# Cross-attention layer with residual, then a recurrent time-mix and channel-mix layer

A Trainium2 kernel in raw Bass, and a series of changes to it. Each change is traced through the code, then its result is given.

`layer0` walks 32 samples as 16 pairs, with four head pairs per sample, and loads two samples ahead on the sync queue. The tensor engine forms `qq` and `z` items in `banks[6]` and `banks[7]`, scores in `banks[0]` to `banks[3]`, transposed probabilities in `banks[4]`, and sums eight heads per sample in `banks[5]`. The scalar engine copies items and takes exponentials, the vector engine takes maxima, reciprocals and PSUM copies and adds the residual, and the gpsimd engine normalises probabilities, rounds `xn` and splits the contexts into a rounded and a remaining part. Counting semaphores such as `pT_ready`, `turned_ready` and `qq_ready` order the engines, with one count per head, item or sample. `layer1` then walks four groups of eight samples through layer norms, projections, a scan along time and the channel mix, and stores `xh`.

## The inputs

The reference program's inputs, by name, type and shape:

~~~text
x: float32 [32, 64, 256]
ctx_2048: float32 [32, 64, 256]
L0_xattn_gamma: float32 [64]
L0_xattn_beta: float32 [64]
L0_xattn_Wq: float32 [512, 64]
L0_xattn_bq: float32 [512]
L0_xattn_Wkv: float32 [1024, 64]
L0_xattn_bkv: float32 [1024]
L0_xattn_Wo: float32 [64, 512]
L0_xattn_bo: float32 [64]
L1_xattn_ln1_w: float32 [256]
L1_xattn_ln1_b: float32 [256]
L1_xattn_ln2_w: float32 [256]
L1_xattn_ln2_b: float32 [256]
L1_xattn_maa_x: float32 [256]
L1_xattn_maa_w: float32 [256]
L1_xattn_maa_k: float32 [256]
L1_xattn_maa_v: float32 [256]
L1_xattn_maa_r: float32 [256]
L1_xattn_maa_g: float32 [256]
L1_xattn_maa_w1: float32 [256, 160]
L1_xattn_maa_w2: float32 [5, 32, 256]
L1_xattn_time_decay: float32 [256]
L1_xattn_decay_w1: float32 [256, 64]
L1_xattn_decay_w2: float32 [64, 256]
L1_xattn_faaaa: float32 [32, 8, 1]
L1_xattn_Wr: float32 [256, 256]
L1_xattn_Wk: float32 [256, 256]
L1_xattn_Wv: float32 [256, 256]
L1_xattn_Wg: float32 [256, 256]
L1_xattn_Wo: float32 [256, 256]
L1_xattn_gn_w: float32 [256]
L1_xattn_gn_b: float32 [256]
L1_xattn_fmaa_k: float32 [256]
L1_xattn_fmaa_r: float32 [256]
L1_xattn_fWk: float32 [256, 256]
L1_xattn_fWr: float32 [256, 256]
L1_xattn_fWv: float32 [256, 256]
~~~

## The kernel

This version passes the check below. Parts that the changes do not touch are left out, as marked.

~~~python
import numpy as np
import concourse.bass as bass
from concourse import mybir
from concourse.alu_op_type import AluOpType as ALU
from contextlib import ExitStack
FP32 = mybir.dt.float32
FR = mybir.dt.float32r
ACT = mybir.ActivationFunctionType
B, L, C = 32, 64, 256
P = 128
PAIRS = B // 2
CC = 64
HP = 4
UNITS = 2 * HP
QT = C // P
VW = CC + 1
G = 8
GROUPS = B // G
GT = G * L
TT = GT // P
CT = C // P
HS = 8
MAA = 5
MD = 32
DD = 64
EPS = 1e-5
VECTORS = ["ln1_w", "ln1_b", "ln2_w", "ln2_b", "maa_x", "maa_w", "maa_k", "maa_v", "maa_r", "maa_g",
           "time_decay", "faaaa", "gn_w", "gn_b", "fmaa_k", "fmaa_r"]
SQUARES = ["Wr", "Wk", "Wv", "Wg", "Wo", "fWk", "fWr", "fWv"]
FIELDS0 = [("wqn", HP * P), ("wkn", HP * P), ("wvn", HP * P), ("bqz", HP * P), ("wo", HP * CC), ("bv", HP),
           ("gamma", 1), ("beta", 1), ("bo", 1), ("is_hi", 1), ("is_lo", 1), ("mean64", P), ("pick", 2 * P)]
FIELDS = [*[(n, CT) for n in VECTORS],
# ... lines 33 to 41 left out
OFF, WIDTH = offsets(FIELDS)
OFF0, WIDTH0 = offsets(FIELDS0)
def build(nc, x, xs, ctxs, params, params0, shift, state, out):
    es = ExitStack()
    with es:
        def sb(name, shape):
            return es.enter_context(nc.sbuf_tensor(name, shape, FP32))
        def sem(name):
            return es.enter_context(nc.semaphore(name))
        params_sb = sb("params_sb", [P, WIDTH])
        def par(name, *dims):
            at, width = OFF[name]
            v = params_sb[:, at:at + width]
            if len(dims) == 2:
                v = v.rearrange("p (a b) -> p a b", a=dims[0])
            return v
        banks = [es.enter_context(nc.psum_tensor(f"bank{b}", [P, 512], FP32)) for b in range(8)]
        X = sb("X", [P, PAIRS, C])
# ... lines 60 to 65 left out
def buffers(build_layer):
    def run(nc, *args):
        with ExitStack() as es:
            build_layer(nc, lambda name, shape, dtype=FP32: es.enter_context(nc.sbuf_tensor(name, shape, dtype)),
                        *args)
    return run
@buffers
def layer0(nc, sb, sem, ident, banks, X, shift_sb, state_sb, eps, params_sb, x, xs, ctxs, params, params0, shift,
           state):
    p0 = sb("params0_sb", [P, WIDTH0])
    def par0(name, *dims):
        at, width = OFF0[name]
        t = p0[:, at:at + width]
        return t.rearrange("p (a b) -> p a b", a=dims[0]) if dims else t
# ... lines 80 to 83 left out
    H = 2 * HP
# ... lines 85 to 98 left out
    w2 = sb("w2", [P, H, P], FR)
    wz = sb("wz", [P, H, CC], FR)
    xd = [sb(f"xd{s}", [P, C]) for s in range(2)]
    cd = [sb(f"cd{s}", [P, C]) for s in range(2)]
    xn = sb("xn", [P, C])
    x1 = [sb(f"x1_{s}", [P, C], FR) for s in range(2)]
    x2 = [sb(f"x2_{s}", [P, C], FR) for s in range(2)]
    c1 = [sb(f"c1_{s}", [P, C], FR) for s in range(2)]
    c2 = [sb(f"c2_{s}", [P, C], FR) for s in range(2)]
    qq = sb("qq", [P, 4, 2, C], FR)
    z = [sb(f"z{s}", [P, QT, H * CC]) for s in range(2)]
    probs = sb("probs", [P, 2, 2, QT, C])
    neg_max = sb("neg_max", [P, 2, 4])
    sums = sb("sums", [P, 2, 4])
    recip = sb("recip", [P, 2, 4])
    pT = sb("pT", [P, 2, QT, C])
    o = sb("o", [P, QT, P])
    scores = [[banks[0], banks[1]], [banks[2], banks[3]]]
    turned = banks[4]
    acc = [banks[5][:, s * P:(s + 1) * P].rearrange("p (q c) -> p q c", q=QT) for s in range(2)]
    out_T = banks[5][:, 2 * P:4 * P]
    misc = [banks[6], banks[7]]
    def z_half(parity):
        return banks[4 + parity][:, 0:HP * CC].rearrange("p (h c) -> p h c", h=HP)
    loaded = sem("loaded")
    loaded_params = sem("loaded_params")
    state_loaded = sem("state_loaded")
    sample_loaded = [sem("sample_loaded0"), sem("sample_loaded1")]
    stats_done = sem("stats_done")
    gn_means = sem("gn_means")
    gn_offsets = sem("gn_offsets")
    gn_vars = sem("gn_vars")
    gn_log = sem("gn_log")
    gn_rstd = sem("gn_rstd")
    gn_affine = sem("gn_affine")
    eps_set = sem("eps_set")
    ones_set = sem("ones_set")
    folded = sem("folded")
# ... lines 137 to 144 left out
    max_ready = sem("max_ready")
    probs_ready = sem("probs_ready")
    recip_ready = sem("recip_ready")
    norm_ready = sem("norm_ready")
    turned_ready = sem("turned_ready")
    pT_ready = sem("pT_ready")
    pool_went = sem("pool_went")
    qq_full = sem("qq_full")
    qq_hi = sem("qq_hi")
    qq_ready = sem("qq_ready")
    z_full = sem("z_full")
    z_ready = sem("z_ready")
    acc_ready = sem("acc_ready")
    o_ready = sem("o_ready")
    out_ready = sem("out_ready")
    ITEMS = {0: [("qq", 0)], 1: [("qq", 1), ("z", 0)], 2: [("qq", 2), ("z", 1)], 3: [("qq", 3)]}
    TURN = {("qq", 0): 0, ("qq", 1): 1, ("z", 0): 2, ("qq", 2): 3, ("z", 1): 4, ("qq", 3): 5}
    def bank_of(item):
        return misc[TURN[item] % 2]
    U = HP
    LAST = U * B
    with nc.Block() as block:
        @block.sync
        def _(sp):
            for q in range(4):
                sl = slice(q * PAIRS // 4, (q + 1) * PAIRS // 4)
                sp.dma_start(X[:, sl, :], x[:, sl, :]).then_inc(loaded, 16)
            def load(n, par):
                for half in range(2):
                    rows = slice(CC * half, CC * half + CC)
                    sp.dma_start(xd[par][rows, :], xs[bass.ds(n, 1), :, :]).then_inc(sample_loaded[par], 16)
                    sp.dma_start(cd[par][rows, :], ctxs[bass.ds(n, 1), :, :]).then_inc(sample_loaded[par], 16)
            load(0, 0)
            load(1, 1)
            sp.dma_start(shift_sb[:, :, :, :], shift).then_inc(state_loaded, 16)
            sp.dma_start(state_sb[:, :, :, :], state).then_inc(state_loaded, 16)
            with sp.Fori(0, PAIRS - 1) as i:
                for par in range(2):
                    sp.wait_ge(prepared, 2 * i + (par + 1))
                    sp.wait_ge(xn_ready, 2 * i + (par + 1))
                    load(2 * i + par + 2, par)
            sp.wait_ge(state_loaded, 32)
        @block.gpsimd
        def _(pool):
            def wait_apart(semaphore, value):
                pool.wait_ge(semaphore, value)
                pool.sem_inc(pool_went, 1)
            def prepare(n, par, loads):
                wait_apart(sample_loaded[par], 64 * loads)
                nc.gpsimd.tensor_scalar(c1[par][:, :], cd[par][:, :], 1.0, 0.0, ALU.mult, ALU.add)\
                    .then_inc(rounded, 1)
                pool.wait_ge(rounded, n + 1)
                nc.gpsimd.tensor_tensor(c2[par][:, :], cd[par][:, :], c1[par][:, :].bitcast(FP32), ALU.subtract)\
                    .then_inc(prepared, 1)
                wait_apart(xn_ready, n + 1)
                nc.gpsimd.tensor_scalar(x1[par][:, :], xn[:, :], 1.0, 0.0, ALU.mult, ALU.add).then_inc(x_hi, 1)
            def normalise(g, u):
                s = u % 2
                wait_apart(recip_ready, g + 1)
                for h in range(2):
                    for q in range(QT):
                        n = 2 * h + q
                        row = probs[:, s, h, q, :]
                        nc.gpsimd.tensor_scalar(row, row, recip[:, s, n:n + 1], 1.0, ALU.mult, ALU.mult)\
                            .then_inc(norm_ready, 1)
            prepare(0, 0, 1)
            prepare(1, 1, 1)
            normalise(0, 0)
            def body(i, last):
                for s in range(2):
                    for v in range(U):
                        g = 2 * U * i + (U * s + v)
                        if not last or U * s + v + 1 < 2 * U:
                            normalise(g + 1, v + 1)
                        if v == 2 and not last:
                            prepare(2 * i + (s + 2), s, i + 2)
            with pool.Fori(0, PAIRS - 1) as i:
                body(i, False)
            body(PAIRS - 1, True)
        @block.vector
        def _(dve):
            def shape3(bank):
                return bank[:, :].rearrange("p (a n) -> p a n", a=2)
            dve.sem_inc(pT_ready, 1)
            nc.vector.memset(eps[:, :], EPS).then_inc(eps_set, 1)
            for s in range(2):
                nc.vector.memset(x2[s][CC:P, :].bitcast(FP32), 0.0).then_inc(ones_set, 1)
                dve.wait_ge(ones_set, 2 * s + 1)
                nc.vector.memset(x2[s][CC:CC + 2, :].bitcast(FP32), 1.0).then_inc(ones_set, 1)
            dve.wait_ge(loaded, 16 * 4)
            for p in range(PAIRS):
# ... lines 236 to 239 left out
            mean, var = moments[:, :, 0], moments[:, :, 1]
            dve.wait_ge(stats_done, 2 * PAIRS)
            dve.wait_ge(gn_means, 1)
            nc.vector.tensor_tensor(offset[:, :], mean, misc[0][:, 0:PAIRS], ALU.subtract).then_inc(gn_offsets, 1)
            dve.wait_ge(gn_offsets, 1)
            nc.vector.tensor_tensor(spread[:, :], offset[:, :], offset[:, :], ALU.mult).then_inc(gn_offsets, 1)
            dve.wait_ge(gn_offsets, 2)
            nc.vector.tensor_tensor(spread[:, :], spread[:, :], var, ALU.add).then_inc(gn_offsets, 1)
            dve.wait_ge(gn_rstd, 1)
            nc.vector.tensor_scalar(gn_scale[:, :], rstd[:, :], par0("gamma"), None, ALU.mult).then_inc(gn_affine, 1)
# ... lines 250 to 256 left out
            def affine(n, par, loads):
                dve.wait_ge(sample_loaded[par], 64 * loads)
                nc.vector.tensor_scalar(xn[:, :], xd[par][:, :], gn_scale[:, bass.ds(n, 1)],
                                        gn_shift[:, bass.ds(n, 1)], ALU.mult, ALU.add).then_inc(xn_ready, 1)
            def lower_part(n, par):
                dve.wait_ge(x_hi, n + 1)
                nc.vector.tensor_tensor(x2[par][0:CC, :], xn[0:CC, :], x1[par][0:CC, :].bitcast(FP32), ALU.subtract)\
                    .then_inc(x_parts, 1)
                dve.wait_ge(x_parts, n + 1)
            affine(0, 0, 1)
            dve.wait_ge(folded, 1)
            for b in range(2):
                nc.vector.tensor_scalar(wtmp[:, b::2, :], banks[b][:, :].rearrange("p (h n) -> p h n", h=HP),
                                        0.125, None, ALU.mult).then_inc(split, 1)
                nc.vector.tensor_scalar(btmp[:, b::2, :], banks[2 + b][:, :].rearrange("p (h n) -> p h n", h=HP),
                                        0.125, None, ALU.mult).then_inc(split, 1)
                nc.vector.tensor_copy(wz[:, b::2, :], z_half(b)).then_inc(split, 1)
            dve.wait_ge(split, 6)
            nc.vector.tensor_copy(w1[:, :, :], wtmp[:, :, :]).then_inc(split, 1)
# ... lines 276 to 279 left out
            dve.wait_ge(split, 10)
            nc.vector.tensor_copy(w2[0:CC, :, :], wtmp[0:CC, :, :]).then_inc(split, 1)
            nc.vector.tensor_tensor(w1[CC:P, :, :], wtmp[CC:P, :, :], w1[CC:P, :, :].bitcast(FP32), ALU.subtract)\
                .then_inc(split, 1)
# ... lines 284 to 288 left out
            nc.vector.scalar_tensor_tensor(w2[CC:P, :, :], bres[CC:P, :, :], is_lo[CC:P, :], btmp[CC:P, :, :],
                                           ALU.mult, ALU.add).then_inc(split, 1)
            nc.vector.tensor_tensor(out_bias[:, :], par0("bo"), banks[7][:, 0:1], ALU.add).then_inc(split, 1)
            dve.wait_ge(split, 16)
            dve.sem_inc(weights_ready, 1)
            lower_part(0, 0)
            affine(1, 1, 1)
            def row_max(g, u):
                s = u % 2
                dve.wait_ge(scores_ready, g + 1)
                for h in range(2):
                    ins = nc.vector.tensor_reduce(neg_max[:, s, 2 * h:2 * h + 2], shape3(scores[s][h]),
                                                  mybir.AxisListType.X, ALU.max, negate=True)
                ins.then_inc(max_ready, 1)
            def invert_sums(g, u):
                s = u % 2
                dve.wait_ge(probs_ready, 4 * g + 4)
                nc.vector.reciprocal(recip[:, s, :], sums[:, s, :]).then_inc(recip_ready, 1)
            def copy_pT(g, h):
                dve.wait_ge(turned_ready, 2 * g + (h + 1))
                nc.vector.tensor_copy(pT[:, h, :, :], shape3(turned)).then_inc(pT_ready, 1)
            def take_lo(n, v):
                dve.wait_ge(qq_hi, U * n + (v + 1))
                bank = bank_of(("qq", v))
                slot = qq[CC:P, v, :, :]
                nc.vector.tensor_tensor(slot, shape3(bank)[CC:P], slot.bitcast(FP32), ALU.subtract)\
                    .then_inc(qq_ready, 1)
            for v in range(U):
                take_lo(0, v)
            lower_part(1, 1)
            row_max(0, 0)
            row_max(1, 1)
            invert_sums(0, 0)
            def body(i, last):
                for s in range(2):
                    m = 2 * i + s
                    for v in range(U):
                        g = 2 * U * i + (U * s + v)
                        left = 2 * U - (U * s + v) if last else 2 * U
                        if left > 1:
                            invert_sums(g + 1, v + 1)
                        copy_pT(g, 0)
                        if left > 2:
                            row_max(g + 2, v)
                        copy_pT(g, 1)
                        if not (last and s == 1):
                            take_lo(m + 1, v)
                        if v == 2 and not last:
                            affine(m + 2, s, i + 2)
                        if v == 3 and not last:
                            lower_part(m + 2, s)
                    dve.wait_ge(acc_ready, m + 1)
                    nc.vector.tensor_copy(o[:, :, s * CC:(s + 1) * CC], acc[s]).then_inc(o_ready, 1)
                dve.wait_ge(out_ready, i + 1)
                xi = X[:, bass.ds(i, 1), :].rearrange("p a n -> p (a n)")
                nc.vector.scalar_tensor_tensor(xi, out_T, out_bias[:, 0:1], xi, ALU.add, ALU.add)
            with dve.Fori(0, PAIRS - 1) as i:
                body(i, False)
            body(PAIRS - 1, True)
        @block.scalar
        def _(act):
            act.dma_start(p0[:, :], params0).then_inc(loaded_params, 16)
            act.dma_start(params_sb[:, :], params).then_inc(loaded_params, 16)
            act.wait_ge(eps_set, 1)
            act.wait_ge(gn_vars, 1)
            nc.scalar.activation(rstd[:, :], misc[0][:, 2 * B:3 * B], ACT.Ln, bias=eps[:, 0:1]).then_inc(gn_log, 1)
            act.wait_ge(gn_log, 1)
            nc.scalar.activation(rstd[:, :], rstd[:, :], ACT.Exp, scale=-0.5).then_inc(gn_rstd, 1)
            def exps(g, u):
                s = u % 2
                act.wait_ge(max_ready, g + 1)
                for h in range(2):
                    if h == 1 and not isinstance(g, int) or h == 1 and g >= 2:
                        act.wait_ge(turned_ready, 2 * (g - 1))
                    for q in range(QT):
                        n = 2 * h + q
                        nc.scalar.activation(probs[:, s, h, q, :], scores[s][h][:, q * C:(q + 1) * C], ACT.Exp,
                                             bias=neg_max[:, s, n:n + 1], accum_out=sums[:, s, n:n + 1])\
                            .then_inc(probs_ready, 1)
            def take(n, par, item):
                kind, v = item
                bank = bank_of(item)
                if kind == "qq":
                    act.wait_ge(qq_full, U * n + (v + 1))
                    nc.scalar.copy(qq[:, v, :, :], bank[:, :].rearrange("p (a n) -> p a n", a=2)).then_inc(qq_hi, 1)
                else:
                    act.wait_ge(z_full, QT * n + (v + 1))
                    nc.scalar.copy(z[par][:, v, :], bank[:, :]).then_inc(z_ready, 1)
            for v in range(U):
                for item in ITEMS[v]:
                    take(0, 0, item)
            exps(0, 0)
            exps(1, 1)
            def body(i, last):
                for s in range(2):
                    for v in range(U):
                        g = 2 * U * i + (U * s + v)
                        if not last or U * s + v + 2 < 2 * U:
                            exps(g + 2, v)
                        if not (last and s == 1):
                            for item in ITEMS[v]:
                                take(2 * i + (s + 1), 1 - s, item)
            with act.Fori(0, PAIRS - 1) as i:
                body(i, False)
            body(PAIRS - 1, True)
        @block.tensor
        def _(pe):
            pe.wait_ge(loaded_params, 32)
            for h in range(H):
                hp, rows = h // 2, slice(CC * (h % 2), CC * (h % 2) + CC)
                cols = slice(hp * P, hp * P + P)
                nc.tensor.matmul(banks[h % 2][:, cols], wqn[rows, hp, :], wkn[rows, hp, :], start=True, stop=True)
                nc.tensor.matmul(banks[2 + h % 2][:, cols], bqz[rows, hp, :], wkn[rows, hp, :], start=True, stop=True)
                nc.tensor.matmul(z_half(h % 2)[:, hp, :], wvn[rows, hp, :], wo[rows, hp, :],
                                 start=True, stop=True)
            for smp in range(2):
                for hp in range(HP):
                    ins = nc.tensor.matmul(banks[7][CC * smp:CC * smp + CC, 0:1], wo[:, hp, :], bv[:, hp:hp + 1],
                                           start=hp == 0, stop=hp == HP - 1)
            ins.then_inc(folded, 1)
            pe.wait_ge(stats_done, 2 * PAIRS)
            by_sample = [misc[0][:, (1 + k) * B:(2 + k) * B].rearrange("p (i s) -> p i s", s=2) for k in range(2)]
            nc.tensor.matmul(misc[0][:, 0:PAIRS], par0("mean64"), moments[:, :, 0], start=True, stop=True)
            for s in range(2):
                ins = nc.tensor.matmul(by_sample[0][:, :, s], pick[:, s, :], moments[:, :, 0], start=True, stop=True)
            ins.then_inc(gn_means, 1)
            pe.wait_ge(gn_offsets, 3)
            for s in range(2):
                ins = nc.tensor.matmul(by_sample[1][:, :, s], pick[:, s, :], spread[:, :], start=True, stop=True)
            ins.then_inc(gn_vars, 1)
            def product(n, par, item):
                kind, v = item
                bank = bank_of(item)
                first = isinstance(n, int) and n == 0
                if item == ("qq", 0) and not first:
                    pe.wait_ge(z_ready, QT * (n - 1) + 2)
                if item == ("qq", 1) and not first:
                    pe.wait_ge(qq_ready, U * (n - 1) + 4)
                if item == ("z", 0):
                    pe.wait_ge(qq_ready, U * n + 1)
                if item == ("qq", 2):
                    pe.wait_ge(qq_ready, U * n + 2)
                if item == ("z", 1):
                    pe.wait_ge(z_ready, QT * n + 1)
                if item == ("qq", 3):
                    pe.wait_ge(qq_ready, U * n + 3)
                if v == 0:
                    pe.wait_ge(prepared, n + 1)
                    pe.wait_ge(x_parts, n + 1)
                if kind == "qq":
                    for h in range(2):
                        out = bank[:, h * C:(h + 1) * C]
                        nc.tensor.matmul(out, w1[:, 2 * v + h, :], x1[par][:, :], start=True, stop=False)
                        ins = nc.tensor.matmul(out, w2[:, 2 * v + h, :], x2[par][:, :], start=False, stop=True)
                    ins.then_inc(qq_full, 1)
                else:
                    cols = slice(v * P, (v + 1) * P)
                    nc.tensor.matmul(bank[:, :], c1[par][:, cols], wz[:, :, :], start=True, stop=False)
                    nc.tensor.matmul(bank[:, :], c2[par][:, cols], wz[:, :, :], start=False, stop=True)\
                        .then_inc(z_full, 1)
            def score(g, par, v):
                pe.wait_ge(qq_ready, g + 1)
                if not isinstance(g, int) or g >= 2:
                    pe.wait_ge(probs_ready, 4 * (g - 1))
                for h in range(2):
                    for q in range(QT):
                        out = scores[v % 2][h][:, q * C:(q + 1) * C]
                        w = qq[:, v, h, q * P:(q + 1) * P]
                        nc.tensor.matmul(out, w, c1[par][:, :], start=True, stop=False)
                        ins = nc.tensor.matmul(out, w, c2[par][:, :], start=False, stop=True)
                ins.then_inc(scores_ready, 1)
            def turn(g, v, h):
                pe.wait_ge(norm_ready, 4 * g + (2 * h + 2))
                pe.wait_ge(pT_ready, 2 * g + (h + 1))
                for k in range(QT):
                    for q in range(QT):
                        ins = nc.tensor.transpose(turned[:, k * C + q * P:k * C + q * P + P],
                                                  probs[:, v % 2, h, q, k * P:(k + 1) * P], ident)
                ins.then_inc(turned_ready, 1)
            def attend(g, s, v, h):
                pe.wait_ge(pT_ready, 2 * g + (h + 2))
                for k in range(QT):
                    for q in range(QT):
                        head = 2 * v + h
                        ins = nc.tensor.matmul(acc[s][:, q, :], pT[:, h, k, q * P:(q + 1) * P],
                                               z[s][:, k, head * CC:(head + 1) * CC],
                                               start=head == 0 and k == 0 and q == 0,
                                               stop=head == H - 1 and k == QT - 1, skip_group_check=True)
                return ins
            pe.wait_ge(weights_ready, 1)
            for v in range(U):
                for item in ITEMS[v]:
                    product(0, 0, item)
            score(0, 0, 0)
            score(1, 0, 1)
            def body(i, last):
                for s in range(2):
                    m = 2 * i + s
                    for v in range(U):
                        g = 2 * U * i + (U * s + v)
                        turn(g, v, 0)
                        if not last or U * s + v + 2 < 2 * U:
                            score(g + 2, s if v < 2 else 1 - s, (v + 2) % U)
                        turn(g, v, 1)
                        if v == 0:
                            pe.wait_ge(z_ready, 2 * QT * i + QT * (s + 1))
                        attend(g, s, v, 0)
                        if v < U - 1 and not (last and s == 1):
                            for item in ITEMS[v]:
                                product(m + 1, 1 - s, item)
                        ins = attend(g, s, v, 1)
                        if v == U - 1:
                            ins.then_inc(acc_ready, 1)
                            if not (last and s == 1):
                                for item in ITEMS[v]:
                                    product(m + 1, 1 - s, item)
                pe.wait_ge(o_ready, 2 * i + 2)
                for q in range(QT):
                    ins = nc.tensor.transpose(out_T[:, q * P:(q + 1) * P], o[:, q, :], ident)
                ins.then_inc(out_ready, 1)
            with pe.Fori(0, PAIRS - 1) as i:
                body(i, False)
            body(PAIRS - 1, True)
@buffers
def layer1(nc, sb, sem, par, banks, X, shift_sb, state_sb, eps, out):
    ident, ones8, mean8 = par("ident"), par("ones8"), par("mean8")
    spread, gather = par("spread", HS, P), par("gather", HS, P)
    maa_w1, maa_w2, maa_w2g = par("maa_w1", CT, MAA * MD), par("maa_w2"), par("maa_w2g")
    decay_w1, decay_w2 = par("decay_w1", CT, DD), par("decay_w2")
    W = {n: par(n, CT, C) for n in SQUARES}
    vec = {n: par(n) for n in VECTORS}
    stat = sb("stat", [P, TT, 6])
    mom = sb("mom", [P, TT, 2])
    rstd = sb("rstd", [P, TT])
    xh = sb("xh", [P, TT, C])
    xa = sb("xa", [P, CT, G, L + 1])
    sx = sb("sx", [P, CT, GT])
    xx = sb("xx", [P, CT, GT])
# ... lines 527 to 536 left out
    RING = 4
# ... lines 538 to 548 left out
    S = {n: sem("l1_" + n) for n in names}
    def grouped(t):
        return t.rearrange("p (b l) -> p b l", b=G)
    PROJ = [("dec1", 0), ("k", 0), ("k", 1), ("dec2", 0), ("dec2", 1), ("r", 0), ("r", 1), ("v", 0), ("v", 1),
            ("g", 0), ("g", 1)]
    NP = len(PROJ)
    NE = NP - 2
    MIX = [(j, c) for j in (0, 1, 3, 2, 4) for c in range(CT)]
    SRC = {"dec1": 0, "k": 1, "v": 2, "r": 3, "g": 4}
    STEPS = [(c, t) for c in range(CT) for t in range(HS)]
    NS = len(STEPS)
    with nc.Block() as block:
        @block.sync
        def _(sp):
            sp.sem_inc(S["group_free"], 1)
            with sp.Fori(0, GROUPS) as i:
                sp.wait_ge(S["out"], TT // 2 * (i + 1))
                sp.dma_start(out[:, bass.ds(i * TT, TT), :], xh[:, :, :]).then_inc(S["stored"], 16)
                sp.wait_ge(S["stored"], 16 * (i + 1))
                sp.sem_inc(S["group_free"], 1)
        @block.gpsimd
        def _(pool):
            ins = nc.gpsimd.memset(wd[:, :, :, 0:1], 0.0)
            with pool.Fori(0, GROUPS) as i:
                def col0(which, n):
                    for c in range(CT):
                        ins = nc.gpsimd.tensor_copy(xa[:, c, :, 0], shift_sb[:, which, c, bass.ds(i * G, G)])
                        ins.then_inc(S["col0"], 1)
                def diff(n):
                    for c in range(CT):
                        pool.wait_ge(S["xa"], 2 * CT * i + n * CT + c + 1)
                        if c == 0:
                            pool.wait_ge(S["col0"], 2 * CT * i + (n + 1) * CT)
                        nc.gpsimd.tensor_tensor(grouped(sx[:, c, :]), xa[:, c, :, 0:L], xa[:, c, :, 1:L + 1],
                                                ALU.subtract).then_inc(S["sx"], 1)
                pool.wait_ge(S["group_free"], i + 1)
                col0(1, 0)
                diff(0)
                for n, (j, c) in enumerate(MIX):
                    pool.wait_ge(S["mixt"], len(MIX) * i + n + 1)
                    nc.gpsimd.tensor_tensor(grouped(xj[j][:, c, :]), grouped(xj[j][:, c, :]), xa[:, c, :, 1:L + 1],
                                            ALU.add).then_inc(S["xj"], 1)
                for n, (c, t) in enumerate(STEPS):
                    if n < RING:
                        nc.gpsimd.tensor_copy(a[:, n % RING, :, 0], state_sb[:, c, t, bass.ds(i * G, G)])\
                            .then_inc(S["a0"], 1)
                if True:
                    for n, (c, t) in enumerate(STEPS):
                        m = n % RING
                        pool.wait_ge(S["s"], NS * i + n + 1)
                        if n + RING < NS:
                            cn, tn = STEPS[n + RING]
                            nc.gpsimd.tensor_copy(a[:, m, :, 0], state_sb[:, cn, tn, bass.ds(i * G, G)])\
                                .then_inc(S["a0"], 1)
                        pool.wait_ge(S["evac"], NE * i + 7)
                        if n >= RING:
                            pool.wait_ge(S["y"], NS * i + (n - RING + 1))
                        nc.gpsimd.tensor_tensor(rs[:, m, :], r[:, c, :], s[:, m, :], ALU.mult).then_inc(S["rs"], 1)
                pool.wait_ge(S["x2"], 2 * (i + 1))
                col0(0, 1)
                diff(1)
                for c in range(CT):
                    pool.wait_ge(S["kr"], CT * i + c + 1)
                    nc.gpsimd.tensor_tensor(xj[2][:, c, :], we[:, c, :], we[:, c, :], ALU.mult).then_inc(S["kq"], 1)
                for b in range(2):
                    pool.wait_ge(S["fm"], 2 * i + b + 1)
                    nc.gpsimd.tensor_tensor(xh[:, 2 * b:2 * b + 2, :], yd[:, b, :].rearrange("p (a n) -> p a n", a=2),
                                            x2[:, 2 * b:2 * b + 2, :], ALU.add).then_inc(S["out"], 1)
        @block.vector
        def _(dve):
            with dve.Fori(0, GROUPS) as i:
# ... lines 620 to 632 left out
                for c in range(CT):
                    dve.wait_ge(S["sx"], 2 * CT * i + c + 1)
                    nc.vector.scalar_tensor_tensor(grouped(xx[:, c, :]), grouped(sx[:, c, :]),
                                                   vec["maa_x"][:, c:c + 1], xa[:, c, :, 1:L + 1],
                                                   ALU.mult, ALU.add).then_inc(S["xx"], 1)
                maa = ["maa_w", "maa_k", "maa_v", "maa_r", "maa_g"]
                for n, (j, c) in enumerate(MIX):
                    dve.wait_ge(S["mix"], len(MIX) * i + n + 1)
                    nc.vector.scalar_tensor_tensor(xj[j][:, c, :], banks[4 + n % 4][:, :], vec[maa[j]][:, c:c + 1],
                                                   sx[:, c, :], ALU.add, ALU.mult).then_inc(S["mixt"], 1)
                for c in range(CT):
                    dve.wait_ge(S["evac"], NE * i + 6 + c)
                    nc.vector.scalar_tensor_tensor(ruk[:, c, :], k[:, c, :], vec["faaaa"][:, c:c + 1], r[:, c, :],
                                                   ALU.mult, ALU.mult).then_inc(S["ruk"], 1)
                def gates():
                    for c in range(CT):
                        dve.wait_ge(S["sig"], CT * i + c + 1)
                        nc.vector.tensor_tensor(g[:, c, :], banks[(9 + c) % 4][:, :], g[:, c, :], ALU.mult)\
                            .then_inc(S["gate"], 1)
                gates()
                dve.wait_ge(S["wdec"], CT * (i + 1))
                for n, (c, t) in enumerate(STEPS):
# ... lines 655 to 662 left out
                    nc.vector.tensor_tensor_scan(s[:, m, :], wd[:, c, :, :].rearrange("p b l -> p (b l)"),
                                                 a[:, m, :, :].rearrange("p b l -> p (b l)"), 0.0,
                                                 ALU.mult, ALU.add).then_inc(S["s"], 1)
                for c in range(CT):
                    dve.wait_ge(S["q"], CT * i + c + 1)
                    nc.vector.tensor_tensor(yd[:, c, :], banks[2 + c][:, :], v1[:, c, :], ALU.mult).then_inc(S["qv"], 1)
                for c in range(CT):
                    dve.wait_ge(S["qv"], CT * i + c + 1)
                    dve.wait_ge(S["y"], NS * i + (c + 1) * HS)
                    nc.vector.tensor_tensor(yc[:, c, :], banks[c][:, :], yd[:, c, :], ALU.add).then_inc(S["yc"], 1)
                for c in range(CT):
                    dve.wait_ge(S["gm"], CT * i + c + 1)
# ... lines 675 to 679 left out
                for c in range(CT):
                    dve.wait_ge(S["n1"], CT * i + c + 1)
                    nc.vector.tensor_scalar(yd[:, c, :], yd[:, c, :], vec["gn_w"][:, c:c + 1], vec["gn_b"][:, c:c + 1],
                                            ALU.mult, ALU.add).then_inc(S["n2"], 1)
                for c in range(CT):
                    dve.wait_ge(S["n2"], CT * i + c + 1)
                    nc.vector.tensor_tensor(yc[:, c, :], yd[:, c, :], g[:, c, :], ALU.mult).then_inc(S["yg"], 1)
                for b in range(2):
                    dve.wait_ge(S["o"], 2 * i + b + 1)
                    nc.vector.tensor_tensor(x2[:, 2 * b:2 * b + 2, :], banks[4 + b][:, :].rearrange("p (a n) -> p a n", a=2),
                                            X[:, bass.ds(i * TT + 2 * b, 2), :], ALU.add).then_inc(S["x2"], 1)
                dve.wait_ge(S["x2"], 2 * (i + 1))
                layernorm(1, lambda j: x2[:, j, :])
                for c in range(CT):
                    dve.wait_ge(S["sx"], 2 * CT * i + CT + c + 1)
                    for which, (name, done) in enumerate((("fmaa_k", "fk"), ("fmaa_r", "fr"))):
                        nc.vector.scalar_tensor_tensor(grouped(xj[which][:, c, :]), grouped(sx[:, c, :]),
                                                       vec[name][:, c:c + 1], xa[:, c, :, 1:L + 1],
                                                       ALU.mult, ALU.add).then_inc(S[done], 1)
                for b in range(2):
                    dve.wait_ge(S["f"], 2 * i + b + 1)
# ... lines 701 to 704 left out
        def _(act):
            with act.Fori(0, GROUPS) as i:
                act.wait_ge(S["group_free"], i + 1)
                def rstds(n):
                    act.wait_ge(S["mo"], 2 * TT * i + (n + 1) * TT)
                    nc.scalar.activation(rstd[:, :], mom[:, :, 1], ACT.Ln, bias=eps[:, 0:1]).then_inc(S["lg"], 1)
                    act.wait_ge(S["lg"], 2 * i + n + 1)
                    nc.scalar.activation(rstd[:, :], rstd[:, :], ACT.Exp, scale=-0.5).then_inc(S["rs_"], 1)
                def affine(n, w, b, bank):
                    for c in range(CT):
                        act.wait_ge(S["xT"], 2 * CT * i + n * CT + c + 1)
                        nc.scalar.activation(xa[:, c, :, 1:L + 1], grouped(banks[bank + c][:, :]), ACT.Identity,
                                             scale=vec[w][:, c:c + 1], bias=vec[b][:, c:c + 1]).then_inc(S["xa"], 1)
                rstds(0)
                affine(0, "ln1_w", "ln1_b", 0)
                act.wait_ge(S["low"], 2 * i + 1)
                nc.scalar.activation(low1[:, :], banks[2][:, :], ACT.Tanh).then_inc(S["tanh"], 1)
                act.wait_ge(S["low"], 2 * i + 2)
                nc.scalar.activation(low2[:, :], banks[3][0:MD, :], ACT.Tanh).then_inc(S["tanh"], 1)
                dst = {"k": k, "r": r, "v": v1}
                for n, (name, c) in enumerate(PROJ):
                    act.wait_ge(S["proj"], NP * i + n + 1)
                    bank = banks[n % 4]
                    if name == "dec1":
                        nc.scalar.activation(dh[:, :], bank[0:DD, :], ACT.Tanh).then_inc(S["evac"], 1)
                    elif name == "dec2":
                        nc.scalar.activation(we[:, c, :], bank[:, :], ACT.Exp, bias=vec["time_decay"][:, c:c + 1])\
                            .then_inc(S["evac"], 1)
                        act.wait_ge(S["evac"], NE * i + n + 1)
                        nc.scalar.activation(wd[:, c, :, 1:L], grouped(we[:, c, :])[:, :, 0:L - 1], ACT.Exp, scale=-1.0)\
                            .then_inc(S["wdec"], 1)
                    elif name == "g":
                        nc.scalar.activation(g[:, c, :], bank[:, :], ACT.Sigmoid).then_inc(S["sig"], 1)
                    else:
                        nc.scalar.copy(dst[name][:, c, :], bank[:, :]).then_inc(S["evac"], 1)
                for c in range(CT):
                    act.wait_ge(S["yd"], CT * i + c + 1)
                    nc.scalar.activation(xx[:, c, :], yd[:, c, :], ACT.Square).then_inc(S["sq"], 1)
                for c in range(CT):
                    act.wait_ge(S["var"], CT * i + c + 1)
                    nc.scalar.activation(xx[:, c, :], banks[c][:, :], ACT.Ln, bias=eps[:, 0:1]).then_inc(S["lnv"], 1)
                for c in range(CT):
                    act.wait_ge(S["lnv"], CT * i + c + 1)
                    nc.scalar.activation(yc[:, c, :], xx[:, c, :], ACT.Exp, scale=-0.5).then_inc(S["grs"], 1)
                rstds(1)
                affine(1, "ln2_w", "ln2_b", 6)
                for c in range(CT):
                    act.wait_ge(S["kk"], CT * i + c + 1)
                    nc.scalar.activation(we[:, c, :], banks[c][:, :], ACT.Relu).then_inc(S["kr"], 1)
                for b in range(2):
                    act.wait_ge(S["rr"], 2 * i + b + 1)
                    nc.scalar.activation(yc[:, b, :], banks[2 + b][:, :], ACT.Sigmoid).then_inc(S["rg"], 1)
        @block.tensor
        def _(pe):
            with pe.Fori(0, GROUPS) as i:
                pe.wait_ge(S["group_free"], i + 1)
                def turn(n, bank):
                    for c in range(CT):
                        for j in range(TT):
                            if c == 0:
                                pe.wait_ge(S["xh"], 2 * TT * i + n * TT + j + 1)
                            ins = nc.tensor.transpose(banks[bank + c][:, j * P:(j + 1) * P], xh[:, j, c * P:(c + 1) * P],
                                                      ident)
                        ins.then_inc(S["xT"], 1)
                def product(bank, w, src, co):
                    for ci in range(CT):
                        ins = nc.tensor.matmul(bank, w[:, ci, co], src[:, ci, :], start=ci == 0, stop=ci == CT - 1)
                    return ins
                def token_product(b, w, src, bank):
                    for j in range(2):
                        tok = slice((2 * b + j) * P, (2 * b + j + 1) * P)
# ... lines 776 to 780 left out
                pe.wait_ge(S["xx"], CT * (i + 1))
                product(banks[2][:, :], maa_w1, xx, slice(0, P)).then_inc(S["low"], 1)
                product(banks[3][0:MD, :], maa_w1, xx, slice(P, P + MD)).then_inc(S["low"], 1)
                for n, (j, c) in enumerate(MIX):
                    pe.wait_ge(S["tanh"], 2 * i + (2 if j == 4 else 1))
                    if n >= 4:
                        pe.wait_ge(S["mixt"], len(MIX) * i + (n - 3))
                    w, src, at = (maa_w2g, low2, 0) if j == 4 else (maa_w2, low1, MD * j)
                    nc.tensor.matmul(banks[4 + n % 4][:, :], w[at:at + MD, c * P:(c + 1) * P], src[at:at + MD, :],
                                     start=True, stop=True).then_inc(S["mix"], 1)
                order = [j for j, c in MIX if c == 1]
                for n, (name, c) in enumerate(PROJ):
# ... lines 793 to 825 left out
                for c in range(CT):
                    pe.wait_ge(S["ruk"], CT * i + c + 1)
                    nc.tensor.matmul(banks[2 + c][:, :], ones8, ruk[:, c, :], start=True, stop=True).then_inc(S["q"], 1)
                for n in range(NS):
                    if n + RING < NS:
                        spread_v(n + RING)
                    sum_rs(n)
                for c in range(CT):
                    pe.wait_ge(S["yc"], CT * i + c + 1)
                    nc.tensor.matmul(banks[2 + c][:, :], mean8, yc[:, c, :], start=True, stop=True).then_inc(S["gm"], 1)
                for c in range(CT):
                    pe.wait_ge(S["sq"], CT * i + c + 1)
                    nc.tensor.matmul(banks[c][:, :], mean8, xx[:, c, :], start=True, stop=True).then_inc(S["var"], 1)
                pe.wait_ge(S["yg"], CT * (i + 1))
                for b in range(2):
# ... lines 841 to 843 left out
                for c in range(CT):
                    product(banks[c][:, :], W["fWk"], xj[0], slice(c * P, (c + 1) * P)).then_inc(S["kk"], 1)
                pe.wait_ge(S["fr"], CT * (i + 1))
                for b in range(2):
# ... lines 848 to 865 left out
def tiles(a):
    return a.reshape(-1, P, a.shape[1]).transpose(1, 0, 2).reshape(P, -1)
def pack0(inputs):
    def l0(name):
        return np.asarray(inputs["L0_xattn_" + name])
    def twice(a):
        return np.concatenate([a, a], 0)
    def doubled(w):
        return tiles(np.concatenate([w, w], 1))
# ... lines 875 to 883 left out
    def l1(name):
        return np.asarray(inputs["L1_xattn_" + name])
    def padded(a):
        full = np.zeros((P, a.shape[1]), a.dtype)
        full[:a.shape[0]] = a
        return full
# ... lines 890 to 896 left out
def kernel(**inputs):
# ... lines 898 to 906 left out
    aps = {n: nc.dram_tensor(n, v.shape, FP32, kind="ExternalInput").ap() for n, v in arrays.items()}
    out = nc.dram_tensor("out_dram", (PAIRS, P, C), FP32, kind="ExternalOutput").ap()
# ... lines 909 to 914 left out
~~~

## The check

Each version is built for the chip and then run in the instruction-level simulator with its race detector on. The run must end, and the outputs must be finite and agree with the reference within bounds. A version can fail by a data race (a PSUM bank conflict among them), a semaphore race, a deadlock, NaN or inf, wrong values, a read of memory that it has not written, or a refusal by the build. The simulator fills memory that was never written with NaN and refuses most reads of bytes that still belong to an earlier tile.

## Change 1, to the kernel above

~~~diff
--- before.py
+++ after.py
@@ -319,32 +319,41 @@
             row_max(0, 0)
             row_max(1, 1)
             invert_sums(0, 0)
-            def body(i, last):
+            def take_output(m, s):
+                dve.wait_ge(acc_ready, m + 1)
+                nc.vector.tensor_copy(o[:, :, s * CC:(s + 1) * CC], acc[s]).then_inc(o_ready, 1)
+            def add_residual(i):
+                dve.wait_ge(out_ready, i + 1)
+                xi = X[:, bass.ds(i, 1), :].rearrange("p a n -> p (a n)")
+                nc.vector.scalar_tensor_tensor(xi, out_T, out_bias[:, 0:1], xi, ALU.add, ALU.add)
+            def body(i, first, last):
                 for s in range(2):
                     m = 2 * i + s
                     for v in range(U):
                         g = 2 * U * i + (U * s + v)
                         left = 2 * U - (U * s + v) if last else 2 * U
+                        copy_pT(g, 0)
                         if left > 1:
                             invert_sums(g + 1, v + 1)
-                        copy_pT(g, 0)
                         if left > 2:
                             row_max(g + 2, v)
                         copy_pT(g, 1)
+                        if v == 0 and not (first and s == 0):
+                            take_output(m - 1, 1 - s)
                         if not (last and s == 1):
                             take_lo(m + 1, v)
                         if v == 2 and not last:
                             affine(m + 2, s, i + 2)
                         if v == 3 and not last:
                             lower_part(m + 2, s)
-                    dve.wait_ge(acc_ready, m + 1)
-                    nc.vector.tensor_copy(o[:, :, s * CC:(s + 1) * CC], acc[s]).then_inc(o_ready, 1)
-                dve.wait_ge(out_ready, i + 1)
-                xi = X[:, bass.ds(i, 1), :].rearrange("p a n -> p (a n)")
-                nc.vector.scalar_tensor_tensor(xi, out_T, out_bias[:, 0:1], xi, ALU.add, ALU.add)
-            with dve.Fori(0, PAIRS - 1) as i:
-                body(i, False)
-            body(PAIRS - 1, True)
+                        if s == 0 and v == 2 and not first:
+                            add_residual(i - 1)
+            body(0, True, False)
+            with dve.Fori(1, PAIRS - 1) as i:
+                body(i, False, False)
+            body(PAIRS - 1, False, True)
+            take_output(B - 1, 1)
+            add_residual(PAIRS - 1)
         @block.scalar
         def _(act):
             act.dma_start(p0[:, :], params0).then_inc(loaded_params, 16)
@@ -383,11 +392,13 @@
                 for s in range(2):
                     for v in range(U):
                         g = 2 * U * i + (U * s + v)
+                        more = not (last and s == 1)
+                        if more:
+                            take(2 * i + (s + 1), 1 - s, ("qq", v))
                         if not last or U * s + v + 2 < 2 * U:
                             exps(g + 2, v)
-                        if not (last and s == 1):
-                            for item in ITEMS[v]:
-                                take(2 * i + (s + 1), 1 - s, item)
+                        if more and v in (1, 2):
+                            take(2 * i + (s + 1), 1 - s, ("z", v - 1))
             with act.Fori(0, PAIRS - 1) as i:
                 body(i, False)
             body(PAIRS - 1, True)
@@ -481,34 +492,40 @@
                     product(0, 0, item)
             score(0, 0, 0)
             score(1, 0, 1)
-            def body(i, last):
+            def body(i, first, last):
                 for s in range(2):
                     m = 2 * i + s
                     for v in range(U):
                         g = 2 * U * i + (U * s + v)
+                        start, more = first and s == 0 and v == 0, not (last and s == 1)
                         turn(g, v, 0)
                         if not last or U * s + v + 2 < 2 * U:
                             score(g + 2, s if v < 2 else 1 - s, (v + 2) % U)
+                        if not start:
+                            ins = attend(g - 1, s if v else 1 - s, (v - 1) % U, 1)
+                            if v == 0:
+                                ins.then_inc(acc_ready, 1)
+                        if more:
+                            product(m + 1, 1 - s, ("qq", v))
                         turn(g, v, 1)
                         if v == 0:
                             pe.wait_ge(z_ready, 2 * QT * i + QT * (s + 1))
                         attend(g, s, v, 0)
-                        if v < U - 1 and not (last and s == 1):
-                            for item in ITEMS[v]:
-                                product(m + 1, 1 - s, item)
-                        ins = attend(g, s, v, 1)
-                        if v == U - 1:
-                            ins.then_inc(acc_ready, 1)
-                            if not (last and s == 1):
-                                for item in ITEMS[v]:
-                                    product(m + 1, 1 - s, item)
+                        if more and v in (1, 2):
+                            product(m + 1, 1 - s, ("z", v - 1))
+                        if s == 0 and v == 1 and not first:
+                            turn_out(i - 1)
+            def turn_out(i):
                 pe.wait_ge(o_ready, 2 * i + 2)
                 for q in range(QT):
                     ins = nc.tensor.transpose(out_T[:, q * P:(q + 1) * P], o[:, q, :], ident)
                 ins.then_inc(out_ready, 1)
-            with pe.Fori(0, PAIRS - 1) as i:
-                body(i, False)
-            body(PAIRS - 1, True)
+            body(0, True, False)
+            with pe.Fori(1, PAIRS - 1) as i:
+                body(i, False, False)
+            body(PAIRS - 1, False, True)
+            attend(LAST - 1, 1, U - 1, 1).then_inc(acc_ready, 1)
+            turn_out(PAIRS - 1)
 @buffers
 def layer1(nc, sb, sem, par, banks, X, shift_sb, state_sb, eps, out):
     ident, ones8, mean8 = par("ident"), par("ones8"), par("mean8")
~~~

The change delays each pair's output transpose and residual add into the next pair's body, moves the second `attend` of a head pair one step later, and reorders the `qq` copies. Two things are to be checked: whether the partial sums of `acc[0]` keep accumulating across `turn_out`'s transposes into `out_T`, and whether `take_output` has read `acc[1 - s]` before `attend` opens the next sum in `banks[5]`.

From body 1 on, the tensor engine calls `turn_out(i - 1)` at `s == 0 and v == 1`, when `acc[0]` holds heads 0 to 2. `out_T` is the upper half of the same `banks[5]`. `turn` reuses the columns of `turned` for every head, so a transpose overwrites, as a start matmul does. The Trainium skill (PSUM) states that such a start clears the written bits of the whole bank and that two engines may not use one bank and quadrant together. So heads 0 to 2 would be lost, but only from body 1 on.

Body 0 breaks earlier, at `s` 1, `v` 0, `g` 4. The tensor engine posts `acc_ready` 1 with `attend(3, 0, 3, 1)`, then issues `turn(4, 0, 1)`, and `attend(4, 1, 0, 0)` writes `acc[1]` once `z_ready` is 4 and `pT_ready` is 10. `copy_pT(4, 0)` posts that 10. `take_output(0, 0)` stands behind `copy_pT(4, 1)`, whose `turned_ready` 10 covers the tensor engine only through `turn(4, 0, 1)`. Its read of `banks[5]` and the `attend` writes have no order: a data race.

Verdict: it fails with a data race.

Result: the version failed with a data race.

~~~text
PsumBankConflict: PSUM bank conflict (core 0): DVE READ(bank5) and the earlier PE WRITE(bank5) both use PSUM bank 5, partitions 0-31, and nothing orders them: the earlier instruction is PE instruction #213 and engine DVE is only synchronized with PE instructions through #209. Two engines may not access one 2048-byte PSUM bank within the same 32-partition quadrant at the same time, reads included and whether or not their bytes overlap (here partitions 0-127 on PE and 0-127 on DVE): the bank is one single-ported RAM per partition and the hardware does not arbitrate. On trn2 the NEFF runs to completion and NRT reports TRAINIUM_NC_ERROR_TYPE_PSUM_COLLISION (NRT_EXEC_COMPLETED_WITH_ERR, code 1004), a colliding read can return corrupted data and a colliding Activation or DVE write is mostly dropped; measured for every pairing of a PE write, an Activation read or write and a DVE read or write in one block, clean across quadrants and across banks. Order the two with a semaphore wait, or put them on different banks. (neuron-cc's scheduler fences such pairs, in a pass concourse does not run; Tile serializes the accesses to each PSUM bank.)
[cut]
~~~

## Change 2, to the kernel above

~~~diff
--- before.py
+++ after.py
@@ -157,6 +157,7 @@
     acc_ready = sem("acc_ready")
     o_ready = sem("o_ready")
     out_ready = sem("out_ready")
+    residual_added = sem("residual_added")
     ITEMS = {0: [("qq", 0)], 1: [("qq", 1), ("z", 0)], 2: [("qq", 2), ("z", 1)], 3: [("qq", 3)]}
     TURN = {("qq", 0): 0, ("qq", 1): 1, ("z", 0): 2, ("qq", 2): 3, ("z", 1): 4, ("qq", 3): 5}
     def bank_of(item):
@@ -319,17 +320,29 @@
             row_max(0, 0)
             row_max(1, 1)
             invert_sums(0, 0)
-            def body(i, last):
+            def take_output(m, s):
+                dve.wait_ge(acc_ready, m + 1)
+                nc.vector.tensor_copy(o[:, :, s * CC:(s + 1) * CC], acc[s]).then_inc(o_ready, 1)
+            def add_residual(i):
+                dve.wait_ge(out_ready, i + 1)
+                xi = X[:, bass.ds(i, 1), :].rearrange("p a n -> p (a n)")
+                nc.vector.scalar_tensor_tensor(xi, out_T, out_bias[:, 0:1], xi, ALU.add, ALU.add)\
+                    .then_inc(residual_added, 1)
+            def body(i, first, last):
                 for s in range(2):
                     m = 2 * i + s
                     for v in range(U):
                         g = 2 * U * i + (U * s + v)
                         left = 2 * U - (U * s + v) if last else 2 * U
+                        if s == 0 and v == 2 and not first:
+                            add_residual(i - 1)
+                        copy_pT(g, 0)
                         if left > 1:
                             invert_sums(g + 1, v + 1)
-                        copy_pT(g, 0)
                         if left > 2:
                             row_max(g + 2, v)
+                        if v == 0 and not (first and s == 0):
+                            take_output(m - 1, 1 - s)
                         copy_pT(g, 1)
                         if not (last and s == 1):
                             take_lo(m + 1, v)
@@ -337,14 +350,12 @@
                             affine(m + 2, s, i + 2)
                         if v == 3 and not last:
                             lower_part(m + 2, s)
-                    dve.wait_ge(acc_ready, m + 1)
-                    nc.vector.tensor_copy(o[:, :, s * CC:(s + 1) * CC], acc[s]).then_inc(o_ready, 1)
-                dve.wait_ge(out_ready, i + 1)
-                xi = X[:, bass.ds(i, 1), :].rearrange("p a n -> p (a n)")
-                nc.vector.scalar_tensor_tensor(xi, out_T, out_bias[:, 0:1], xi, ALU.add, ALU.add)
-            with dve.Fori(0, PAIRS - 1) as i:
-                body(i, False)
-            body(PAIRS - 1, True)
+            body(0, True, False)
+            with dve.Fori(1, PAIRS - 1) as i:
+                body(i, False, False)
+            body(PAIRS - 1, False, True)
+            take_output(B - 1, 1)
+            add_residual(PAIRS - 1)
         @block.scalar
         def _(act):
             act.dma_start(p0[:, :], params0).then_inc(loaded_params, 16)
@@ -383,11 +394,13 @@
                 for s in range(2):
                     for v in range(U):
                         g = 2 * U * i + (U * s + v)
+                        more = not (last and s == 1)
+                        if more:
+                            take(2 * i + (s + 1), 1 - s, ("qq", v))
                         if not last or U * s + v + 2 < 2 * U:
                             exps(g + 2, v)
-                        if not (last and s == 1):
-                            for item in ITEMS[v]:
-                                take(2 * i + (s + 1), 1 - s, item)
+                        if more and v in (1, 2):
+                            take(2 * i + (s + 1), 1 - s, ("z", v - 1))
             with act.Fori(0, PAIRS - 1) as i:
                 body(i, False)
             body(PAIRS - 1, True)
@@ -481,34 +494,44 @@
                     product(0, 0, item)
             score(0, 0, 0)
             score(1, 0, 1)
-            def body(i, last):
+            def body(i, first, last):
                 for s in range(2):
                     m = 2 * i + s
                     for v in range(U):
                         g = 2 * U * i + (U * s + v)
+                        start, more = first and s == 0 and v == 0, not (last and s == 1)
                         turn(g, v, 0)
                         if not last or U * s + v + 2 < 2 * U:
                             score(g + 2, s if v < 2 else 1 - s, (v + 2) % U)
+                        if not start:
+                            if s == 0 and v == 2 and not first:
+                                pe.wait_ge(residual_added, i)
+                            ins = attend(g - 1, s if v else 1 - s, (v - 1) % U, 1)
+                            if v == 0:
+                                ins.then_inc(acc_ready, 1)
+                        if more:
+                            product(m + 1, 1 - s, ("qq", v))
                         turn(g, v, 1)
                         if v == 0:
                             pe.wait_ge(z_ready, 2 * QT * i + QT * (s + 1))
+                            if not start:
+                                pe.wait_ge(o_ready, m)
                         attend(g, s, v, 0)
-                        if v < U - 1 and not (last and s == 1):
-                            for item in ITEMS[v]:
-                                product(m + 1, 1 - s, item)
-                        ins = attend(g, s, v, 1)
-                        if v == U - 1:
-                            ins.then_inc(acc_ready, 1)
-                            if not (last and s == 1):
-                                for item in ITEMS[v]:
-                                    product(m + 1, 1 - s, item)
+                        if more and v in (1, 2):
+                            product(m + 1, 1 - s, ("z", v - 1))
+                        if s == 0 and v == 1 and not first:
+                            turn_out(i - 1)
+            def turn_out(i):
                 pe.wait_ge(o_ready, 2 * i + 2)
                 for q in range(QT):
                     ins = nc.tensor.transpose(out_T[:, q * P:(q + 1) * P], o[:, q, :], ident)
                 ins.then_inc(out_ready, 1)
-            with pe.Fori(0, PAIRS - 1) as i:
-                body(i, False)
-            body(PAIRS - 1, True)
+            body(0, True, False)
+            with pe.Fori(1, PAIRS - 1) as i:
+                body(i, False, False)
+            body(PAIRS - 1, False, True)
+            attend(LAST - 1, 1, U - 1, 1).then_inc(acc_ready, 1)
+            turn_out(PAIRS - 1)
 @buffers
 def layer1(nc, sb, sem, par, banks, X, shift_sb, state_sb, eps, out):
     ident, ones8, mean8 = par("ident"), par("ones8"), par("mean8")
~~~

The change moves each pair's output transpose and residual add into the next pair's body, delays the second `attend` of a head pair, and adds waits on `o_ready` and the new `residual_added`. Two things are to be checked: whether each wait on `residual_added` and `o_ready` is met without a cycle between the engines, and whether `acc[0]` keeps its partial sums when `turn_out` writes `out_T`.

`take_output(m - 1, 1 - s)` raises `o_ready` to `m`. It stands before `copy_pT(g, 1)` and needs `acc_ready` `m`, which the `attend` ahead of `pe.wait_ge(o_ready, m)` posts. The vector work in front of it needs `score(g + 2)` and `exps(g + 1)`, both fed by tensor work issued before that wait. In body `i`, `turn_out(i - 1)` posts `out_ready` `i` at `v` 1, `add_residual(i - 1)` opens the vector step `v` 2 and posts `residual_added` `i`, and the tensor engine asks for `i` only in its own `v` 2. No circle forms.

`turn_out` runs after `attend(g, 0, 1, 0)`, so `acc[0]` then holds heads 0, 1 and 2. `out_T` is columns 256 to 511 of the same bank. Transposes that rewrite `turned` each time carry a start, and the Trainium skill (PSUM) says a start clears the written bits of the whole 2 KiB bank. Head 3 follows with `start` false, finds clear bits and overwrites both `q` halves. Samples 2, 4 up to 30 lose three of eight heads, so the values are wrong.

Verdict: it gives wrong values.

Result: the version gave wrong values.

~~~text
output 0 (32, 64, 256): relative error 2.527e-01 (under 2e-2 is asked for); farthest at (8, 31, 233): -4.63641357421875 for -815.6122436523438
~~~

## Change 3, to the kernel above

~~~diff
--- before.py
+++ after.py
@@ -116,8 +116,8 @@
     scores = [[banks[0], banks[1]], [banks[2], banks[3]]]
     turned = banks[4]
     acc = [banks[5][:, s * P:(s + 1) * P].rearrange("p (q c) -> p q c", q=QT) for s in range(2)]
-    out_T = banks[5][:, 2 * P:4 * P]
     misc = [banks[6], banks[7]]
+    out_T = misc[0][:, 0:C]
     def z_half(parity):
         return banks[4 + parity][:, 0:HP * CC].rearrange("p (h c) -> p h c", h=HP)
     loaded = sem("loaded")
~~~

The change places `out_T` in the first `C` columns of `misc[0]` instead of the upper half of `banks[5]`. Two things are to be checked: whether the scalar engine has copied `("z", 1)` out of `misc[0]` before the output transposes write there, and whether the vector engine has read `out_T` before `product` writes the next `("qq", 0)` into that bank.

`TURN` gives `misc[0]` to `("qq", 0)`, `("z", 0)` and `("z", 1)`, and `misc[1]` to `("qq", 3)`. The output transposes wait for `o_ready` of `2 * i + 2`, posted by the copy of `acc[1]`. The vector queue holds that copy behind `take_lo(m + 1, 3)`, which waits for the `qq_hi` of `("qq", 3)`. The scalar engine issues that item's copy after the one of `("z", 1)`, and its queue is strict FIFO by the Trainium skill (PSUM). `("z", 1)` has therefore left the bank. In the last pair `s` 1 has no items, and the wait on `z_ready` there asks for 64, all copies of 32 samples.

The residual add is the last vector instruction of a body, so `copy_pT(g, 0)` of the next body stands behind it. `product` of `("qq", 0)` stands behind `attend(g, s, 0, 0)`, which waits for `pT_ready` of `2 * g + 2`, the count of that copy. The read of `out_T` precedes the write. Each `product` closes its groups of two matmuls before returning, so the transposes clear no open sum in `banks[6]`.

Verdict: it passes the check.

Result: the version passed the check.
